# A change to a kernel

A Trainium2 kernel in raw Bass. Each change is traced through the code before it is run; then its result is given, and at the end why.

## The inputs

From the reference program:

~~~python
kernel_name = 'mk_recurrent_d1_jaxref_r8_d548a4'
~~~

The reference program's inputs, by name, type and shape:

~~~text
L0_attn_X: float32 [4, 1024, 128]
L0_attn_Wq: float32 [128, 1024]
L0_attn_Wk: float32 [128, 1024]
L0_attn_Wv: float32 [128, 1024]
L0_attn_Wpost: float32 [1024, 128]
L0_ffn_weight: float32 [128, 128]
L0_ffn_bias: float32 [128]
~~~

## The kernel

This version passes the check below. Parts that the changes do not touch are left out, as marked.

~~~python
from contextlib import ExitStack
import concourse.bass as bass
from concourse import mybir
def gated_attention_kernel(nc, x, wq, wk, wv, wpost, ffn_w, ffn_b, ident_in, neg_eye_in, out):
    F32, F32R = mybir.dt.float32, mybir.dt.float32r
    ALU, ACT, AX = mybir.AluOpType, mybir.ActivationFunctionType, mybir.AxisListType
    P = 128
    B, S, D = x.shape
    HD = wq.shape[1]
    DH = 64
    HP = HD // (2 * DH)
    NP = B * HP
    NT = B * S // P
    KT = S // P
    HALF = 512
    NS = 2 * NP
    QT = HALF // P
    NB = S // P
# ... lines 19 to 25 stand in the diff
    def extras(s, r):
        n, half = s // 2, s % 2
        before, behind = [], []
        if half == 0:
            if n + 1 < NP and r < 2:
                before.append(("qk"[r], n + 1, 0))
# ... lines 32 to 34 left out
            if r == 3 and n > 0:
                before.append(("ffn", n - 1))
        else:
            if n + 1 < NP and r == 0:
                before.append(("v", n + 1, 0))
# ... lines 40 to 44 left out
        if r == 2 - half and s > 0:
            before.append(("den", s - 1))
        if r == 2 and half == 1:
            before.append(("quant", n))
        return before, behind
    def fills(s, r):
        if s == 0 and r < 2:
            return [(1, 4 * r + i) for i in range(4)]
        at = (s + 1, 2 * r + 4) if r < 2 else (s + 2, 2 * r - 4)
        return [(at[0], at[1] + i) for i in (0, 1)] if at[0] < NS else []
    FILLS = [("v", 0, 0), ("v", 0, 1), ("turn", 0)]
    for s in range(NS):
        for r in range(4):
            for part in extras(s, r):
                FILLS += part
# ... lines 60 to 65 stand in the diff
        sb = lambda n, s, d=F32: ctx.enter_context(nc.sbuf_tensor(n, s, d))
        sem = lambda n: ctx.enter_context(nc.semaphore(n))
        w_q, w_k, w_v = (sb(f"w_{n}", [P, HD]) for n in "qkv")
        xT = [sb(f"xTs{b}", [P, S]) for b in range(B)]
        with ExitStack() as rounded:
            sbr = lambda n, s: rounded.enter_context(nc.sbuf_tensor(n, s, F32R))
            q_hi, q_lo = ([sbr(f"{n}{z}", [P, S]) for z in (0, 1)] for n in ("q_hi", "q_lo"))
            k_hi, k_lo = ([sbr(f"{n}{z}", [P, S]) for z in (0, 1)] for n in ("k_hi", "k_lo"))
            max_rows = [sbr(f"max_rows{z}", [P, HALF]) for z in (0, 1)]
# ... lines 75 to 91 stand in the diff
        x_in = sb("x_in", [P, NB, D])
        squares = sb("squares", [P, NB, D])
# ... lines 94 to 109 stand in the diff
                flat(vals[0]), q_hi_back[1][:, :], q_lo_back[1][:, :], k_hi_back[1][:, :]]
        back += [flat(probs[k]) for k in range(KT)]
        home = back + [att[k][:, :] for k in range(HP)]
        wp = w_v[:, :].rearrange("p (h d) -> p h d", d=D)
        x_back = [rows_back[0][:, :], rows_back[1][:, :], k_lo_back[1][:, 0:HALF], k_lo_back[1][:, HALF:S], raw[0][:, :], inv[0][:, :], raw[1][:, :], inv[1][:, :]]
        TC = HALF // P
        NC = NT // TC
        scores = [ctx.enter_context(nc.psum_tensor(f"scores{u}", [P, 2, HALF], F32)) for u in (0, 1)]
        acc = ctx.enter_context(nc.psum_tensor("acc", [P, HALF], F32))
        peaks = ctx.enter_context(nc.psum_tensor("peaks", [P, 2, HALF], F32))
        extra = ctx.enter_context(nc.psum_tensor("extra", [P, HALF], F32))
        x_loaded, ident_loaded, consts_loaded = sem("x_loaded"), sem("ident_loaded"), sem("consts_loaded")
        ffn_w_loaded = sem("ffn_w_loaded")
        w0_loaded, w_loaded = sem("w0_loaded"), sem("w_loaded")
        x0_loaded = [sem(f"x0_loaded{k}") for k in (0, 1)]
        summed, means_ready, squared, centred = sem("summed"), sem("means_ready"), sem("squared"), sem("centred")
        var_summed, var_ready, root_ready = sem("var_summed"), sem("var_ready"), sem("root_ready")
        inverse_ready, refined, xn_ready = sem("inverse_ready"), sem("refined"), sem("xn_ready")
        block_maxima, block_scales, block_inverses = sem("block_maxima"), sem("block_scales"), sem("block_inverses")
        xT_ready = sem("xT_ready")
        blocks_step, unscaled, quant_step, w_quantised = sem("blocks_step"), sem("unscaled"), sem("quant_step"), sem("w_quantised")
        att_loaded = [sem(f"att_loaded{k}") for k in range(NP - HP)]
        x_loaded_back = [sem(f"x_loaded_back{c}") for c in range(NC)]
        wp_loaded, gated, gelu_done = sem("wp_loaded"), sem("gated"), sem("gelu_done")
        post_done, post_read, res_step, result_done, written = (sem(k) for k in ("post_done", "post_read", "res_step", "result_done", "written"))
        consts_set = sem("consts_set")
        first_filled = sem("first_filled")
# ... lines 137 to 143 stand in the diff
        inverted, normalised = sem("inverted"), sem("normalised")
        stored = [sem(f"stored{k}") for k in range(HP)]
        block = ctx.enter_context(nc.Block())
        N_SET = 9
        first = {("x", 0, 0): scores[0][:, 0, :], ("q", 0, 0): acc[:, :], ("k", 0, 0): extra[:, :],
                 ("x", 0, 1): scores[0][:, 1, :], ("q", 0, 1): scores[1][:, 0, :], ("k", 0, 1): scores[1][:, 1, :]}
# ... lines 150 to 154 left out
        def high_number(use):
            name, n, half = use
            return 4 * n + 1 + ("qk".index(name) + 2 * half if n == 0 else 2 * "qk".index(name) + half)
        def above(eng, s, value):
            if value > 0:
                eng.wait_ge(s, value)
        def is_filled(eng, use):
            if use in first:
                eng.wait_ge(first_filled, FIRST.index(use) + 1)
            else:
                eng.wait_ge(extra_filled, fill_number[use] + 1)
        def bank(use):
# ... lines 167 to 172 stand in the diff
                sp.dma_start(x_in[:, :, :], x[b].rearrange("(t p) d -> p t d", p=P)).then_inc(x_loaded, 16)
            for k in (0, 1):
                ts = slice(k * NB // 2, (k + 1) * NB // 2)
# ... lines 176 to 182 stand in the diff
            sp.dma_start(neg_eye[:, :], neg_eye_in).then_inc(consts_loaded, 16)
            sp.dma_start(bias[:, :], ffn_b.rearrange("(a d) -> a d", a=1).broadcast_to([P, D])).then_inc(consts_loaded, 16)
            def load_next_x(b):
                sp.wait_ge(xn_ready, 2 * b)
                load_x(b)
            def store_att(s):
                p, cols = s // 2, halves[s % 2]
                sp.wait_ge(normalised, s + 1)
                sp.dma_start(att_d[p, :, cols], att[p % HP][:, cols]).then_inc(stored[p % HP], 16)
            def load_att(p):
# ... lines 193 to 207 stand in the diff
                if half == 1 and n % HP == 4 and n // HP + 2 < B:
                    load_next_x(n // HP + 2)
                if s == NS - 3:
                    for k in range(HP):
                        sp.wait_ge(stored[k], 32 * (B - 1))
                    is_filled(sp, ("v", NP - 1, 1))
# ... lines 214 to 225 stand in the diff
            for p in range(HP, HP + 5):
                load_att(p)
            sp.wait_ge(scores_ready, KT * NS)
            for c in (0, 1):
# ... lines 230 to 232 left out
            sp.wait_ge(pv_done, KT * NS)
            sp.wait_ge(probs_summed, (KT - 1) * NS)
# ... lines 235 to 238 left out
            sp.wait_ge(normalised, NS)
            for c in range(4, NC):
                load_x_back(c)
            for c in range(NC):
                sp.wait_ge(result_done, c + 1)
                sp.dma_start(out_t[:, c * TC:(c + 1) * TC, :], xn[c // 2][:, c % 2 * TC:(c % 2 + 1) * TC, :]).then_inc(written, 16)
            sp.wait_ge(written, 16 * NC)
        @block.tensor
        def _(pe):
            mm = nc.tensor.matmul
            col = [(0, 0), (0, DH)]
            row = [(0, 0), (DH, 0)]
# ... lines 251 to 260 left out
            def project(use):
                name, n, half = use
                z, at = n % 2, (n % HP) * P
# ... lines 264 to 267 left out
                for h in (0, 1):
                    last = mm(w[own[h], :], weights[:, at + h * DH:at + (h + 1) * DH], xT[n // HP][:, halves[half]],
                              start=True, stop=True, tile_position=col[h])
                last.then_inc(filled, 1)
            def project_v(use):
                _, n, half = use
                at = (n % HP) * P
# ... lines 275 to 277 left out
                for t in range(QT):
                    for h in (0, 1):
                        tokens = half * HALF + t * P + h * DH
                        last = mm(w[own[h], t * P:(t + 1) * P], xT[n // HP][:, tokens:tokens + DH], w_v[:, at:at + P],
                                  start=True, stop=True, tile_position=col[h])
                last.then_inc(filled, 1)
            def transpose_x(use):
# ... lines 285 to 287 left out
                for t in range(QT):
                    for h in (0, 1):
                        last = mm(w[own[h], t * P:(t + 1) * P], xn[b][:, half * QT + t, own[h]], ident[:, :],
                                  start=True, stop=True, tile_position=col[h])
                last.then_inc(filled, 1)
            def sums(use):
                s = use[1]
                w, filled = fill(use)
                pe.wait_ge(probs_summed, 7 * s + 7)
                for h in (0, 1):
                    last = mm(w[own[h], :], ones[:, :], prob_sum[s % 2][:, h, :], start=True, stop=True, tile_position=col[h])
                last.then_inc(filled, 1)
            def turn(use):
                w, filled = fill(use)
                pe.wait_ge(maxima_ready, use[1] + 1)
                for h in (0, 1):
                    last = mm(w[own[h], 0:P], maxes[:, h, :], ident[:, :], start=True, stop=True, tile_position=col[h])
                last.then_inc(filled, 1)
            def turn_square(use, src):
                w, filled = fill(use)
                if use[0] == "w":
                    pe.wait_ge(w_quantised, 1)
                else:
                    is_read(pe, ("quant", use[1]))
                for h in (0, 1):
                    last = mm(w[own[h], 0:P], src[:, own[h]], ident[:, :], start=True, stop=True, tile_position=col[h])
                last.then_inc(filled, 1)
            def ffn(use):
                w, filled = fill(use)
                is_read(pe, ("turn_x", use[1]))
                for h in (0, 1):
                    last = mm(w[own[h], 0:D], quant_T[:, own[h]], ffn_wT[:, :], start=True, stop=True, tile_position=col[h])
                last.then_inc(filled, 1)
            def run(use):
                kind = use[0]
                if kind in ("q", "k"):
                    project(use)
                elif kind == "v":
                    project_v(use)
                elif kind == "x":
                    transpose_x(use)
                elif kind == "den":
                    sums(use)
                elif kind == "turn":
                    turn(use)
                elif kind == "turn_x":
                    turn_square(use, quant[use[1] % 2][:, :])
# ... lines 335 to 341 stand in the diff
                n, z = s // 2, (s // 2) % 2
                t, keys = (s % 2) * QT + f // 2, halves[f % 2]
                if s % 2 == 0 and f < 2:
                    pe.wait_ge(highs_ready, 4 * n + 3 + f)
                above(pe, peaks_read, 8 * s + f)
                for h in (0, 1):
                    last = mm(peaks[:, h, :], q_hi[z][own[h], t * P:(t + 1) * P], k_hi[z][own[h], keys],
                              start=True, stop=True, tile_position=row[h])
                last.then_inc(peaks_filled, 1)
            def score(s, j):
                z, qs, ks = (s // 2) % 2, halves[s % 2], slice(j * P, (j + 1) * P)
                if j == 0 and s == 0:
                    pe.wait_ge(peaks_read, 8)
                if j == 0 and s < 2:
# ... lines 356 to 382 stand in the diff
                keys = halves[f % 2]
                pe.wait_ge(highs_ready, 2 if f % 2 == 0 else 4)
                above(pe, peaks_read, i - 1)
                for h in (0, 1):
                    last = mm((peaks if i % 2 == 0 else scores[0])[:, h, :], q_hi[0][own[h], f // 2 * P:(f // 2 + 1) * P],
                              k_hi[0][own[h], keys], start=True, stop=True, tile_position=row[h])
                last.then_inc(peaks_filled, 1)
# ... lines 390 to 406 left out
            for s in range(NS):
                for r in range(4):
                    before, behind = extras(s, r)
# ... lines 410 to 432 left out
            def post(p, half):
                b, h = p // HP, p % HP
                for t in range(TC):
                    for i in (0, 1):
                        tokens = half * HALF + t * P + i * DH
                        last = mm(scores[b % 2][own[i], half, t * D:(t + 1) * D], home[p][:, tokens:tokens + DH], wp[:, h, :],
                                  start=(h == 0 and t == 0), stop=(h == HP - 1 and t == TC - 1), tile_position=col[i])
                if h == HP - 1:
                    last.then_inc(post_done, 1)
            pe.wait_ge(wp_loaded, 16)
            pe.wait_ge(probs_ready, KT * NS)
# ... lines 444 to 456 left out
        def _(act):
            sa = nc.scalar
            def negate_means(p):
                b, t0, nt = parts[p]
                act.wait_ge(summed, p + 1)
                sa.activation(stats[:, 5, b, t0:t0 + nt], stats[:, 0, b, t0:t0 + nt], ACT.Copy, scale=-1.0 / D).then_inc(means_ready, 1)
            def centre(p):
                b, t0, nt = parts[p]
                act.wait_ge(means_ready, p + 1)
                for t in range(t0, t0 + nt):
                    last = sa.activation(x_in[:, t, :], x_in[:, t, :], ACT.Identity, bias=stats[:, 5, b, t:t + 1])
                last.then_inc(centred, 1)
            def square(p):
                b, t0, nt = parts[p]
                act.wait_ge(centred, p + 1)
                sa.activation(squares[:, t0:t0 + nt, :], x_in[:, t0:t0 + nt, :], ACT.Square).then_inc(squared, 1)
            def root(p):
# ... lines 474 to 476 left out
                sa.activation(var, var, ACT.Identity, scale=1.0 / D, bias=eps[:, :]).then_inc(var_ready, 1)
                act.wait_ge(var_ready, p + 1)
                sa.activation(stats[:, 2, b, t0:t0 + nt], var, ACT.Sqrt).then_inc(root_ready, 1)
            def scale_rows(b, part):
                act.wait_ge(refined, 4 * part_of(b, 0) + 4)
                for t in range(4 * part, 4 * part + 4):
                    last = sa.activation(xn[b][:, t, :], x_in[:, t, :], ACT.Copy, scale=stats[:, 3, b, t:t + 1])
                last.then_inc(xn_ready, 1)
            def unscale(t):
                act.wait_ge(block_inverses, t // NB + 1)
                act.wait_ge(extra_read, number["quant", t])
                for c in range(QBK):
                    last = sa.activation(extra[:, 2 * P + c * QB:2 * P + (c + 1) * QB], xn[t // NB][:, t % NB, c * QB:(c + 1) * QB],
                                         ACT.Copy, scale=blk_inv[:, t, c:c + 1])
                last.then_inc(unscaled, 1)
            def gates(b):
                for t in range(b * NB, (b + 1) * NB):
                    is_read(act, ("ffn", t))
                sa.activation(gate[:, b * NB:(b + 1) * NB, :], gate[:, b * NB:(b + 1) * NB, :], ACT.Silu).then_inc(gated, 1)
            def gelu(p):
# ... lines 497 to 500 left out
                sa.activation(home[p], home[p], ACT.Gelu).then_inc(gelu_done, 1)
            def copy_xT(use):
                _, b, half = use
                is_filled(act, use)
                sa.copy(xT[b][:, halves[half]], bank(use)).then_inc(xT_ready, 1)
            def copy_xT_later(use):
                _, b, half = use
                is_filled(act, use)
                sa.copy(xT[b][:, halves[half]], bank(use)).then_inc(extra_read, 1)
            def high(use):
                name, n, half = use
                is_filled(act, use)
                dst = (q_hi if name == "q" else k_hi)[n % 2]
                sa.copy(dst[:, halves[half]], bank(use)).then_inc(highs_ready, 1)
            def copy_v(use):
                _, n, half = use
                is_filled(act, use)
                sa.copy(vals[n % 2][:, half * QT:(half + 1) * QT, :].rearrange("p t e -> p (t e)"), bank(use)).then_inc(extra_read, 1)
            def copy_sums(s):
                above(act, normalised, s - 1)
                is_filled(act, ("den", s))
                sa.copy(inv[s % 2][:, :], extra[:, :]).then_inc(extra_read, 1)
            def copy_square(use, dst):
                is_filled(act, use)
                sa.copy(dst[:, :], extra[:, 0:P]).then_inc(extra_read, 1)
            def copy_acc(s):
# ... lines 527 to 538 stand in the diff
                negate_means(p)
            for p in (0, 1):
                square(p)
                root(p)
            for half in (0, 1):
                copy_xT(("x", 0, half))
                for name in "qk":
                    high((name, 0, half))
            for half in (0, 1):
                copy_v(("v", 0, half))
            for s in range(NS):
                n, half = s // 2, s % 2
                ahead = n + 1 < NP
# ... lines 552 to 563 stand in the diff
                            high(("q", n + 1, 1))
                        if ahead and half == 1:
# ... lines 566 to 572 stand in the diff
                        if half == 1:
                            copy_sums(s - 1)
                        if half == 1 and n % HP in (4, 5) and later < B:
                            copy_xT_later(("x", later, n % HP - 4))
                    if r == 2:
                        if s > 0 and half == 0:
                            copy_sums(s - 1)
                        if half == 0 and n > 0:
                            copy_square(("turn_x", n - 1), quant_T)
# ... lines 582 to 606 left out
        def _(pool):
            gp = nc.gpsimd
            gp.memset(ones[:, :], 1.0).then_inc(consts_set, 1)
            gp.memset(ones_r[:, :].bitcast(F32), 1.0).then_inc(consts_set, 1)
            gp.memset(minus_r[:, :].bitcast(F32), -1.0).then_inc(consts_set, 1)
            for z in (0, 1):
                gp.memset(max_rows[z][:, :].bitcast(F32), 0.0).then_inc(consts_set, 1)
            gp.memset(maxes[:, :, :], 0.0).then_inc(consts_set, 1)
            gp.memset(maxima[:, :], 0.0).then_inc(consts_set, 1)
# ... lines 616 to 622 stand in the diff
                gp.tensor_tensor(att[p % HP][:, halves[s % 2]], raw[s % 2][:, :], inv[s % 2][:, :], ALU.mult).then_inc(normalised, 1)
            def refine(p):
                b, t0, nt = parts[p]
                var, r, t = (stats[:, k, b, t0:t0 + nt] for k in (1, 3, 4))
                pool.wait_ge(inverse_ready, p + 1)
                gp.tensor_tensor(t, r, r, ALU.mult).then_inc(refined, 1)
                pool.wait_ge(refined, 4 * p + 1)
                gp.tensor_tensor(t, t, var, ALU.mult).then_inc(refined, 1)
                pool.wait_ge(refined, 4 * p + 2)
                gp.tensor_scalar(t, t, -0.5, 1.5, ALU.mult, ALU.add).then_inc(refined, 1)
                pool.wait_ge(refined, 4 * p + 3)
                gp.tensor_tensor(r, r, t, ALU.mult).then_inc(refined, 1)
            def floor_blocks(b):
                blocks = blk_max[:, b * NB:(b + 1) * NB, :]
                pool.wait_ge(block_maxima, b + 1)
                gp.tensor_scalar(blocks, blocks, 1.0 / Q_MAX, Q_EPS, ALU.mult, ALU.max).then_inc(block_scales, 1)
            refine(0)
            refine(1)
            for s in range(NS):
                later = s // 2 // HP + 1
                for j in range(1, KT):
# ... lines 644 to 648 left out
                        if s // 2 % HP == 4 and j == 7:
                            floor_blocks(later)
                    pool.wait_ge(probs_ready, 8 * s + j + 1)
                    if j == 1 and s > 1:
# ... lines 653 to 660 stand in the diff
            normalise(NS - 1)
        @block.vector
        def _(dve):
            v = nc.vector
            def sum_rows(p):
# ... lines 666 to 670 left out
                v.tensor_reduce(stats[:, 0, b, t0:t0 + nt], x_in[:, t0:t0 + nt, :], AX.X, ALU.add).then_inc(summed, 1)
            def sum_squares(p):
                b, t0, nt = parts[p]
                dve.wait_ge(squared, p + 1)
                v.tensor_reduce(stats[:, 1, b, t0:t0 + nt], squares[:, t0:t0 + nt, :], AX.X, ALU.add).then_inc(var_summed, 1)
            def invert_root(p):
                b, t0, nt = parts[p]
                dve.wait_ge(root_ready, p + 1)
                v.reciprocal(stats[:, 3, b, t0:t0 + nt], stats[:, 2, b, t0:t0 + nt]).then_inc(inverse_ready, 1)
            def centre_first(p):
                _, t0, nt = parts[p]
                rows = x_in[:, t0:t0 + nt, :]
                dve.wait_ge(means_ready, p + 1)
                v.tensor_tensor(rows, rows, stats[:, 5, 0, t0:t0 + nt].unsqueeze(2).broadcast_to([P, nt, D]), ALU.add).then_inc(centred, 1)
            def scale_first(p):
                _, t0, nt = parts[p]
                dve.wait_ge(refined, 4 * p + 4)
                v.tensor_tensor(xn[0][:, t0:t0 + nt, :], x_in[:, t0:t0 + nt, :],
                                stats[:, 3, 0, t0:t0 + nt].unsqueeze(2).broadcast_to([P, nt, D]), ALU.mult).then_inc(xn_ready, 1)
            def block_max(b):
                dve.wait_ge(xn_ready, 2 * b + 2)
                v.tensor_reduce(blk_max[:, b * NB:(b + 1) * NB, :].rearrange("p t c -> p (t c)"),
                                xn[b][:, :, :].rearrange("p t (c q) -> p (t c) q", q=QB), AX.X, ALU.max,
                                apply_absolute_value=True).then_inc(block_maxima, 1)
            def block_inverse(b):
                ts = slice(b * NB, (b + 1) * NB)
                dve.wait_ge(block_scales, b + 1)
                v.reciprocal(blk_inv[:, ts, :], blk_max[:, ts, :]).then_inc(block_inverses, 1)
            n_blocks = [0]
            def block_step(ins):
                n_blocks[0] += 1
                ins.then_inc(blocks_step, 1)
# ... lines 703 to 709 stand in the diff
            def quantise(before, part, src, dst, q, g, tile, done_sem):
                blocked = lambda a: a.rearrange("p (c q) -> p c q", q=QB)
                spread = lambda a: a[:, tile, :].unsqueeze(2).broadcast_to([P, QBK, QB])
                word = lambda a: a.bitcast(mybir.dt.int32)
                done = [before + (0, 3, 5, 8)[part] + (part > 0 and src is not None)]
                def step(ins):
                    ins.then_inc(quant_step, 1)
                    done[0] = done[0] + 1
                    dve.wait_ge(quant_step, done[0])
                h, f = (t[:, :] for t in tmp)
                BIG = 1.5 * 2.0 ** 24
                if part == 0:
                    if src is not None:
                        step(v.tensor_tensor(blocked(q), blocked(src), spread(blk_inv), ALU.mult))
                    step(v.tensor_tensor(word(g), word(q), word(exponent[:, :]).broadcast_to([P, D]), ALU.bitwise_and))
                    step(v.tensor_scalar(h, g, 1.0, 0.0625, ALU.max, ALU.mult))
                    step(v.scalar_tensor_tensor(g, h, BIG, q, ALU.mult, ALU.add))
                elif part == 1:
                    step(v.scalar_tensor_tensor(f, h, -BIG, g, ALU.mult, ALU.add))
                    step(v.tensor_tensor(q, q, f, ALU.subtract))
                elif part == 2:
                    step(v.tensor_tensor(q, q, h, ALU.add))
                    step(v.scalar_tensor_tensor(q, q, 0.0, h, ALU.is_le, ALU.mult))
                    step(v.scalar_tensor_tensor(g, q, -2.0, f, ALU.mult, ALU.add))
                else:
                    v.tensor_tensor(blocked(dst), blocked(g), spread(blk_max), ALU.mult).then_inc(done_sem, 1)
# ... lines 736 to 740 left out
            def gate_argument(t):
                is_filled(dve, ("ffn", t))
                v.tensor_tensor(gate[:, t, :], extra[:, 0:D], bias[:, :], ALU.add).then_inc(extra_read, 1)
# ... lines 744 to 750 left out
            def reduce_peaks(s, f):
# ... lines 752 to 754 left out
                v.tensor_reduce(half_maxes[:, :, f // 2, f % 2], peaks[:, :, :], AX.X, ALU.max).then_inc(peaks_read, 1)
            def join_maxima(s):
                dve.wait_ge(peaks_read, 8 * s + 8)
                joined = maxes[:, :, 0:QT] if s == 0 else maxima[:, 0:2 * QT].rearrange("p (h t) -> p h t", h=2)
                v.tensor_reduce(joined, half_maxes[:, :, :, :], AX.X, ALU.max).then_inc(maxima_ready, 1)
            def turn_squares(s):
                dve.wait_ge(maxima_ready, s + 1)
                above(dve, max_stored, 16 * (s - 1))
                v.transpose(turned[:, :], maxima[:, :]).then_inc(maxima_turned, 1)
            def spread_first_rows():
                is_filled(dve, ("turn", 0))
                v.tensor_tensor(first_rows[:, :].rearrange("r (k p) -> r k p", k=QT),
                                extra[:, 0:P].unsqueeze(1).broadcast_to([P, QT, P]),
                                neg_eye[:, :].unsqueeze(2).broadcast_to([P, QT, P]), ALU.mult).then_inc(extra_read, 1)
            def invert(s, c):
                if c == 0:
                    is_read(dve, ("den", s))
                cols = slice(c * P, (c + 1) * P)
                v.reciprocal(inv[s % 2][:, cols], inv[s % 2][:, cols]).then_inc(inverted, 1)
            def first_reduce(i):
                f = FIRST_PEAKS[i]
# ... lines 776 to 786 stand in the diff
                centre_first(p)
            for p in (0, 1):
                sum_squares(p)
            for p in (0, 1):
                invert_root(p)
            for p in (0, 1):
                scale_first(p)
# ... lines 794 to 800 stand in the diff
            low(("q", 0, 1))
            low(("k", 0, 1))
            for i in range(1, 8):
# ... lines 804 to 807 left out
            for s in range(NS):
                n, half = s // 2, s % 2
                ahead, later = n + 1 < NP, n // HP + 1
                even = half == 0 and ahead
                for r in range(4):
                    todo = fills(s, r)
                    for at in todo[:1]:
                        reduce_peaks(*at)
                    if r == 1 and even:
# ... lines 817 to 824 stand in the diff
                        reduce_peaks(*at)
                    if r == 1 and s > 0 and s + 1 < NS:
                        join_maxima(s + 1)
# ... lines 828 to 831 left out
                    if r == 1 and s > 0 and s + 1 < NS:
                        turn_squares(s + 1)
                    for at in todo[2:]:
                        reduce_peaks(*at)
                    if r == 1 and s == 0:
                        join_maxima(1)
# ... lines 838 to 845 stand in the diff
                        block_inverse(0)
                    if later < B:
                        if half == 0 and r == 3 and n % HP == 2:
# ... lines 849 to 859 left out
            def result(c):
                b, half = c // 2, c % 2
                rows = xn[b][:, half * TC:(half + 1) * TC, :]
                as_rows = lambda a: a.rearrange("p (t d) -> p t d", d=D)
                dve.wait_ge(post_done, c + 1)
                v.tensor_tensor(rows, as_rows(scores[b % 2][:, half, :]), rows, ALU.add).then_inc(post_read, 1)
                dve.wait_ge(post_read, c + 1)
                dve.wait_ge(gated, b + 1)
                v.tensor_tensor(rows, rows, gate[:, c * TC:(c + 1) * TC, :], ALU.mult).then_inc(res_step, 1)
# ... lines 869 to 876 stand in the diff
                invert(NS - 1, c)
            gate_argument(NP - 1)
            for c in range(2, NC):
                result(c)
_INS = ["L0_attn_X", "L0_attn_Wq", "L0_attn_Wk", "L0_attn_Wv", "L0_attn_Wpost", "L0_ffn_weight", "L0_ffn_bias"]
def kernel(**inputs):
# ... lines 883 to 887 left out
    def add(name, a):
        arrays[name] = a
        args.append(nc.dram_tensor(name, a.shape, mybir.dt.from_np(a.dtype), kind="ExternalInput").ap())
# ... lines 891 to 893 left out
    add("neg_identity", -np.tile(np.eye(64, 4, dtype=np.float32), (2, 1)))
# ... lines 895 to 898 left out
~~~

## The check

Each version is built for the chip and then run in the instruction-level simulator with its race detector on. The run must end, and the outputs must be finite and agree with the reference within bounds. A version can fail by a data race, a semaphore race, a deadlock, NaN or inf, wrong values, a read of memory that it has not written, or a refusal by the build. The simulator fills memory that was never written with NaN and refuses most reads of bytes that still belong to an earlier tile.

## Change 1, to the kernel above

~~~diff
--- before.py
+++ after.py
@@ -19,7 +19,9 @@
     QBK = 4
     SQ = 32
     LN_EPS, Q_EPS, Q_MAX, QB = 1e-5, 1e-30, 7.5, 32
-    max_d = nc.dram_tensor("max_scratch", (1, P // SQ, SQ, SQ), F32, kind="Internal").ap()
+    max_d = nc.dram_tensor("max_scratch", (2 * (HALF // P), P // SQ, SQ), F32, kind="Internal").ap()
+    sum_d = nc.dram_tensor("sum_scratch", (2, HALF), F32, kind="Internal").ap()
+    inv_d = nc.dram_tensor("inv_scratch", (2, HALF), F32, kind="Internal").ap()
     att_d = nc.dram_tensor("att_scratch", (NP, P, S), F32, kind="Internal").ap()
     x_t = x.rearrange("b (t p) d -> p (b t) d", p=P)
     out_t = out.rearrange("b (t p) d -> p (b t) d", p=P)
@@ -60,6 +62,14 @@
     FILLS += [("den", NS - 1), ("turn_x", NP - 1), ("ffn", NP - 1)]
     number = {use: i for i, use in enumerate(FILLS)}
     fill_number = {use: i for i, use in enumerate(u for u in FILLS if u[0] != "quant")}
+    def by_vector(s, j):
+        return s > 0 and j % 2 == 0
+    def order(s):
+        return [j if s == 0 else j ^ 1 for j in range(KT)]
+    def exps_until(s, j):
+        return KT * s + order(s).index(j) + 1
+    def subtractions_until(s, j):
+        return KT // 2 * (s - 1) + j // 2 + 1
     own = [slice(0, DH), slice(DH, P)]
     halves = (slice(0, HALF), slice(HALF, S))
     with ExitStack() as ctx:
@@ -75,17 +85,19 @@
         q_hi_back, q_lo_back, k_hi_back = ([sb(f"{n}_back{z}", [P, S]) for z in (0, 1)] for n in ("q_hi", "q_lo", "k_hi"))
         k_lo_back = [sb(f"k_lo_back{z}", [P, S]) for z in (0, 1)]
         rows_back = [sb(f"rows_back{z}", [P, HALF]) for z in (0, 1)]
-        first_rows = sb("first_rows", [P, HALF], F32R)
         maxima, turned = sb("maxima", [P, SQ]), sb("turned", [P, SQ])
         ones_r, minus_r = sb("ones_r", [P, P], F32R), sb("minus_r", [P, P], F32R)
         vals = [sb(f"vals{z}", [P, KT, P]) for z in (0, 1)]
         probs = [sb(f"probs{k}", [P, 2, HALF]) for k in range(KT)]
         prob_sum = [sb(f"prob_sum{z}", [P, 2, HALF]) for z in (0, 1)]
-        raw = [sb(f"raw{z}", [P, HALF]) for z in (0, 1)]
+        with ExitStack() as early:
+            first_rows = early.enter_context(nc.sbuf_tensor("first_rows", [P, HALF], F32R))
+        raw = [sb(f"raw{z}", [P, HALF]) for z in (1, 0)][::-1]
+        max_rep = [sb(f"max_rep{z}", [P, 2, HALF]) for z in (0, 1)]
+        sums_flat = sb("sums_flat", [P, 2 * HALF // P])
         inv = [sb(f"inv_sum{z}", [P, HALF]) for z in (0, 1)]
         att = [sb(f"att{k}", [P, S]) for k in range(HP)]
         half_maxes = sb("half_maxes", [P, 2, QT, 2])
-        maxes = sb("maxes", [P, 2, DH])
         ident = sb("ident2", [P, P])
         ones = sb("ones", [P, DH])
         neg_eye = sb("neg_eye", [P, QT])
@@ -94,16 +106,16 @@
         xn = [sb(f"xn{b}", [P, NB, D]) for b in range(B)]
         stats = sb("stats", [P, 6, B, NB])
         eps, spare = sb("eps", [P, 1]), sb("spare", [P, 1])
-        ffn_in = sb("ffn_in", [P, D])
         exponent = sb("exponent", [P, 1])
         quant = [sb(f"quant{z}", [P, D]) for z in (0, 1)]
         tmp = [sb(f"quant_tmp{k}", [P, D]) for k in (0, 1)]
         blk_max, blk_inv = sb("blk_max", [P, NT + 1, QBK]), sb("blk_inv", [P, NT + 1, QBK])
-        ffn_wq = sb("ffn_wq", [P, D])
         ffn_wT = sb("ffn_wT", [P, D])
         quant_T = sb("quant_T", [P, D])
         bias = sb("bias", [P, D])
         gate = sb("gate", [P, NT, D])
+        ffn_in, ffn_wq = gate[:, NT - 1, :], gate[:, NT - 2, :]
+        maxes = gate[:, NT - 3, :].rearrange("p (h t) -> p h t", h=2)
         flat = lambda a: a[:, :, :].rearrange("p a b -> p (a b)")
         back = [flat(x_in), flat(squares), xT[0][:, :], xT[1][:, :], xT[2][:, :], xT[3][:, :], w_q[:, :], w_k[:, :],
                 q_hi_back[0][:, :], q_lo_back[0][:, :], k_hi_back[0][:, :], k_lo_back[0][:, :],
@@ -137,7 +149,10 @@
         extra_filled, extra_read = sem("extra_filled"), sem("extra_read")
         peaks_filled, peaks_read = sem("peaks_filled"), sem("peaks_read")
         maxima_ready, maxima_turned = sem("maxima_ready"), sem("maxima_turned")
-        max_stored, max_loaded = sem("max_stored"), sem("max_loaded")
+        max_stored, max_loaded, rep_loaded = sem("max_stored"), sem("max_loaded"), sem("rep_loaded")
+        subtracted = sem("subtracted")
+        sums_stored, sums_loaded = sem("sums_stored"), sem("sums_loaded")
+        flat_inverted, inv_stored, inv_loaded = sem("flat_inverted"), sem("inv_stored"), sem("inv_loaded")
         highs_ready, lows_ready = sem("highs_ready"), sem("lows_ready")
         scores_ready, probs_ready, probs_summed = sem("scores_ready"), sem("probs_ready"), sem("probs_summed")
         pv_done, acc_read = sem("pv_done"), sem("acc_read")
@@ -167,6 +182,8 @@
             return first.get(use, extra[:, :])
         def is_read(eng, use):
             eng.wait_ge(extra_read, number[use] + 1)
+        def inverted_in_place(s):
+            return s >= NS - 2
         @block.sync
         def _(sp):
             def load_x(b):
@@ -176,7 +193,7 @@
                 sp.dma_start(x_in[:, ts, :], x[0].rearrange("(t p) d -> p t d", p=P)[:, ts, :]).then_inc(x0_loaded[k], 16)
             for w, src in ((w_q, wq), (w_k, wk), (w_v, wv)):
                 sp.dma_start(w[:, 0:P], src[:, 0:P]).then_inc(w0_loaded, 16)
-            sp.dma_start(ffn_in[:, :], ffn_w).then_inc(ffn_w_loaded, 16)
+            sp.dma_start(ffn_in, ffn_w).then_inc(ffn_w_loaded, 16)
             sp.dma_start(ident[:, :], ident_in).then_inc(ident_loaded, 16)
             for w, src in ((w_q, wq), (w_k, wk), (w_v, wv)):
                 sp.dma_start(w[:, P:HD], src[:, P:HD]).then_inc(w_loaded, 16)
@@ -193,15 +210,37 @@
                 sp.dma_start(home[p], att_d[p, :, :]).then_inc(att_loaded[p], 16)
             def load_x_back(c):
                 sp.dma_start(x_back[c].rearrange("p (t d) -> p t d", d=D), x_t[:, c * TC:(c + 1) * TC, :]).then_inc(x_loaded_back[c], 16)
-            def turn_maxima(s):
+            def store_maxima(s):
                 sp.wait_ge(maxima_turned, s)
                 above(sp, max_loaded, 32 * (s - 1))
-                sp.dma_start(max_d.rearrange("a g c q -> (a g c) q"), turned[:, :]).then_inc(max_stored, 16)
-                sp.wait_ge(max_stored, 16 * s)
+                above(sp, rep_loaded, 16 * (s - 1))
+                for g in range(P // SQ):
+                    sp.dma_start(max_d[:, g, :], turned[g * SQ:g * SQ + 2 * QT, :]).then_inc(max_stored, 16)
+            def load_maxima(s):
+                sp.wait_ge(max_stored, 16 * (P // SQ) * s)
                 above(sp, scores_ready, KT * (s - 1))
                 for h in (0, 1):
-                    row = max_rows[s % 2][h * DH:h * DH + 1, :].bitcast(F32).rearrange("p (t g q) -> p t g q", t=QT, q=SQ)
-                    sp.dma_start(row, max_d[:, :, h * QT:(h + 1) * QT, :].rearrange("a g t q -> a t g q")).then_inc(max_loaded, 16)
+                    sp.dma_start(max_rows[s % 2][h * DH:h * DH + 1, :].bitcast(F32),
+                                 max_d[h * QT:(h + 1) * QT, :, :].rearrange("(a t) g q -> a (t g q)", a=1)).then_inc(max_loaded, 16)
+                above(sp, subtracted, KT // 2 * (s - 2))
+                sp.dma_start(max_rep[s % 2][:, :, :].rearrange("p h q -> p (h q)"),
+                             max_d.rearrange("(a c) g q -> a (c g q)", a=1).broadcast_to([P, 2 * HALF])).then_inc(rep_loaded, 16)
+            def store_sums(s):
+                is_read(sp, ("den", s))
+                above(sp, sums_loaded, 16 * s)
+                for h in (0, 1):
+                    sp.dma_start(sum_d[h:h + 1, :], inv[s % 2][h * DH:h * DH + 1, :]).then_inc(sums_stored, 16)
+            def load_sums(s):
+                sp.wait_ge(sums_stored, 32 * (s + 1))
+                above(sp, inv_stored, 16 * s)
+                sp.dma_start(sums_flat[:, :], sum_d.rearrange("h (a b) -> (h a) b", b=2 * HALF // P)).then_inc(sums_loaded, 16)
+            def spread_inverse(s):
+                sp.wait_ge(flat_inverted, s + 1)
+                above(sp, inv_loaded, 32 * s)
+                sp.dma_start(inv_d.rearrange("h (a b) -> (h a) b", b=2 * HALF // P), sums_flat[:, :]).then_inc(inv_stored, 16)
+                sp.wait_ge(inv_stored, 16 * (s + 1))
+                for h in (0, 1):
+                    sp.dma_start(inv[s % 2][own[h], :], inv_d[h:h + 1, :].broadcast_to([DH, HALF])).then_inc(inv_loaded, 16)
             load_next_x(1)
             for s in range(NS - 1):
                 n, half = s // 2, s % 2
@@ -214,12 +253,23 @@
                     sp.wait_ge(var_summed, part_of(B - 1, 0) + 1)
                     for p in range(HP // 2):
                         load_att(p)
-                turn_maxima(s + 1)
+                if s > 1 and not inverted_in_place(s - 2):
+                    spread_inverse(s - 2)
+                summed_already = half == 1
+                if s > 0 and summed_already and not inverted_in_place(s - 1):
+                    store_sums(s - 1)
+                store_maxima(s + 1)
+                load_maxima(s + 1)
+                if s > 0 and not summed_already and not inverted_in_place(s - 1):
+                    store_sums(s - 1)
+                if s > 0 and not inverted_in_place(s - 1):
+                    load_sums(s - 1)
                 if s == NS - 3:
                     for p in range(HP // 2, HP):
                         load_att(p)
                 if 1 < s < 2 * (NP - HP) + 2:
                     store_att(s - 2)
+            spread_inverse(NS - 3)
             sp.dma_start(wp, wpost.rearrange("(h p) d -> p h d", p=P)).then_inc(wp_loaded, 16)
             sp.wait_ge(scores_ready, KT * (NS - 2))
             sp.wait_ge(pv_done, KT * (NS - 2))
@@ -335,7 +385,7 @@
                 elif kind == "quant":
                     pass
                 elif kind == "w":
-                    turn_square(use, ffn_wq[:, :])
+                    turn_square(use, ffn_wq)
                 else:
                     ffn(use)
             def peak(s, f):
@@ -356,27 +406,35 @@
                     pe.wait_ge(lows_ready, 4)
                 elif j == 0:
                     is_read(pe, ("k", s // 2, 1))
-                above(pe, probs_ready, 8 * s + j - 1)
+                last_s, last_j = (s, j - 2) if j > 1 else (s - 1, KT - 2 + j)
+                if last_s >= 0 and by_vector(last_s, last_j):
+                    pe.wait_ge(subtracted, subtractions_until(last_s, last_j))
+                elif last_s >= 0:
+                    pe.wait_ge(probs_ready, exps_until(last_s, last_j))
                 w = scores[j % 2]
-                for left, right, begins in ((k_hi, q_hi, True), (k_hi, q_lo, False), (k_lo, q_hi, False)):
+                products = ((k_hi, q_hi), (k_hi, q_lo), (k_lo, q_hi))
+                for i, (left, right) in enumerate(products):
                     for h in (0, 1):
-                        mm(w[:, h, :], left[z][own[h], ks], right[z][own[h], qs], start=begins, stop=False, tile_position=row[h])
-                if j == 0 and s == 0:
-                    is_read(pe, ("turn", 0))
-                elif j == 0:
-                    pe.wait_ge(max_loaded, 32 * s)
-                sign, rows = (minus_r, max_rows[s % 2]) if s > 0 else (ones_r, first_rows)
-                for h in (0, 1):
-                    last = mm(w[:, h, :], sign[own[h], :], rows[own[h], :], start=False, stop=True, tile_position=row[h])
+                        last = mm(w[:, h, :], left[z][own[h], ks], right[z][own[h], qs], start=(i == 0),
+                                  stop=(i == 2 and by_vector(s, j)), tile_position=row[h])
+                if not by_vector(s, j):
+                    if s == 0 and j == 0:
+                        is_read(pe, ("turn", 0))
+                    elif s > 0 and j == 1:
+                        pe.wait_ge(max_loaded, 32 * s)
+                    sign, rows = (minus_r, max_rows[s % 2]) if s > 0 else (ones_r, first_rows)
+                    for h in (0, 1):
+                        last = mm(w[:, h, :], sign[own[h], :], rows[own[h], :], start=False, stop=True, tile_position=row[h])
                 last.then_inc(scores_ready, 1)
-            def weigh(s, j):
-                if j == 0:
+            def weigh(s, k):
+                j = order(s)[k]
+                if k == 0:
                     above(pe, acc_read, s)
                     is_read(pe, ("v", s // 2, 1))
-                pe.wait_ge(probs_ready, 8 * s + j + 1)
+                pe.wait_ge(probs_ready, 8 * s + k + 1)
                 for h in (0, 1):
                     last = mm(acc[own[h], :], vals[(s // 2) % 2][:, j, own[h]], probs[j][:, h, :],
-                              start=(j == 0), stop=(j == KT - 1), tile_position=col[h])
+                              start=(k == 0), stop=(k == KT - 1), tile_position=col[h])
                 last.then_inc(pv_done, 1)
             def first_peak(i):
                 f = FIRST_PEAKS[i]
@@ -527,12 +585,19 @@
                 act.wait_ge(pv_done, 8 * s + 8)
                 above(act, normalised, s - 1)
                 sa.copy(raw[s % 2][:, :], acc[:, :]).then_inc(acc_read, 1)
-            def exps(s, j):
-                act.wait_ge(scores_ready, 8 * s + j + 1)
-                if s > 0:
-                    act.wait_ge(pv_done, 8 * (s - 1) + j + 1)
-                    act.wait_ge(probs_summed, 7 * (s - 1) + max(1, j))
-                sa.activation(probs[j][:, :, :], scores[j % 2][:, :, :], ACT.Exp, scale=DH ** -0.5).then_inc(probs_ready, 1)
+            def exps(s, k):
+                j = order(s)[k]
+                if by_vector(s, j):
+                    act.wait_ge(subtracted, subtractions_until(s, j))
+                    src = probs[j]
+                else:
+                    act.wait_ge(scores_ready, 8 * s + j + 1)
+                    src = scores[j % 2]
+                    if s > 0:
+                        before = order(s - 1).index(j)
+                        act.wait_ge(pv_done, 8 * (s - 1) + before + 1)
+                        act.wait_ge(probs_summed, 7 * (s - 1) + max(1, before))
+                sa.activation(probs[j][:, :, :], src[:, :, :], ACT.Exp, scale=DH ** -0.5).then_inc(probs_ready, 1)
             act.wait_ge(consts_set, N_SET)
             sa.activation(spare[:, :], eps[:, :], ACT.Sqrt)
             for p in (0, 1):
@@ -552,12 +617,17 @@
                 later = n // HP + 1
                 for r in range(4):
                     exps(s, 2 * r)
-                    exps(s, 2 * r + 1)
+                    if s == 0:
+                        exps(s, 2 * r + 1)
+                    if r == 0 and ahead and half == 0:
+                        high(("q", n + 1, 0))
+                    if r == 0 and ahead and half == 1:
+                        copy_v(("v", n + 1, 0))
+                    if r == 1 and ahead and half == 0:
+                        high(("k", n + 1, 0))
+                    if s > 0:
+                        exps(s, 2 * r + 1)
                     if r == 0:
-                        if ahead and half == 0:
-                            high(("q", n + 1, 0))
-                        if ahead and half == 1:
-                            copy_v(("v", n + 1, 0))
                         if s > 0:
                             copy_acc(s - 1)
                         if ahead and half == 0:
@@ -566,7 +636,6 @@
                             copy_v(("v", n + 1, 1))
                     if r == 1:
                         if ahead and half == 0:
-                            high(("k", n + 1, 0))
                             high(("k", n + 1, 1))
                         if half == 1 and n == 0:
                             copy_square(("w",), ffn_wT)
@@ -616,7 +685,10 @@
             gp.memset(exponent[:, :].bitcast(mybir.dt.int32), 0x7F800000).then_inc(consts_set, 1)
             gp.memset(eps[:, :], LN_EPS).then_inc(consts_set, 1)
             def normalise(s):
-                pool.wait_ge(inverted, 4 * s + 4)
+                if inverted_in_place(s):
+                    pool.wait_ge(inverted, 4 * (s - NS + 2) + 4)
+                else:
+                    pool.wait_ge(inv_loaded, 32 * (s + 1))
                 pool.wait_ge(acc_read, s + 1)
                 p = s // 2
                 above(pool, stored[p % HP], 32 * (p // HP))
@@ -653,8 +725,8 @@
                         is_filled(pool, ("den", s - 2))
                     if j > 1:
                         pool.wait_ge(probs_summed, 7 * s + j - 1)
-                    before = probs[0] if j == 1 else prob_sum[s % 2]
-                    gp.tensor_tensor(prob_sum[s % 2][:, :, :], before[:, :, :], probs[j][:, :, :], ALU.add).then_inc(probs_summed, 1)
+                    before = probs[order(s)[0]] if j == 1 else prob_sum[s % 2]
+                    gp.tensor_tensor(prob_sum[s % 2][:, :, :], before[:, :, :], probs[order(s)[j]][:, :, :], ALU.add).then_inc(probs_summed, 1)
                     if j == (7, 5)[s % 2] and s > 1:
                         normalise(s - 2)
             normalise(NS - 2)
@@ -703,7 +775,7 @@
                 dve.wait_ge(blocks_step, n_blocks[0])
             def blocks_w():
                 dve.wait_ge(ffn_w_loaded, 16)
-                block_step(v.tensor_reduce(blk_max[:, NT, :], ffn_in[:, :].rearrange("p (c q) -> p c q", q=QB), AX.X, ALU.max,
+                block_step(v.tensor_reduce(blk_max[:, NT, :], ffn_in.rearrange("p (c q) -> p c q", q=QB), AX.X, ALU.max,
                                            apply_absolute_value=True))
                 block_step(v.tensor_scalar(blk_max[:, NT, :], blk_max[:, NT, :], 1.0 / Q_MAX, Q_EPS, ALU.mult, ALU.max))
                 block_step(v.reciprocal(blk_inv[:, NT, :], blk_max[:, NT, :]))
@@ -776,11 +848,17 @@
                 dve.wait_ge(peaks_filled, i + 1)
                 v.tensor_reduce(half_maxes[:, :, f // 2, f % 2], (peaks if i % 2 == 0 else scores[0])[:, :, :], AX.X, ALU.max
                                 ).then_inc(peaks_read, 1)
-            INVERTED_AMID = (((2, 0),), (), (), ((1, 0),)), (((2, 1),), ((2, 3),), (), ())
-            INVERTED_BEHIND = (((2, 1),), ((2, 2),), ((2, 3),), ()), (((2, 2),), (), (), ())
-            def invert_if_any(s, c):
-                if s >= 0:
-                    invert(s, c)
+            def subtract_maxima(s, j):
+                if j == 0:
+                    dve.wait_ge(rep_loaded, 16 * s)
+                dve.wait_ge(scores_ready, 8 * s + j + 1)
+                before = order(s - 1).index(j)
+                dve.wait_ge(pv_done, 8 * (s - 1) + before + 1)
+                dve.wait_ge(probs_summed, 7 * (s - 1) + max(1, before))
+                v.tensor_tensor(probs[j][:, :, :], scores[j % 2][:, :, :], max_rep[s % 2][:, :, :], ALU.subtract).then_inc(subtracted, 1)
+            def invert_flat(s):
+                dve.wait_ge(sums_loaded, 16 * (s + 1))
+                v.reciprocal(sums_flat[:, :], sums_flat[:, :]).then_inc(flat_inverted, 1)
             for p in (0, 1):
                 sum_rows(p)
             for p in (0, 1):
@@ -794,7 +872,7 @@
             blocks_w()
             dve.wait_ge(consts_set, N_SET)
             for part in range(4):
-                quantise(0, part, ffn_in[:, :], ffn_wq[:, :], ffn_wT[:, :], quant_T[:, :], NT, w_quantised)
+                quantise(0, part, ffn_in, ffn_wq, ffn_wT[:, :], quant_T[:, :], NT, w_quantised)
             low(("q", 0, 0))
             low(("k", 0, 0))
             first_reduce(0)
@@ -817,8 +895,8 @@
                         low(("q", n + 1, 1))
                     if r == 2 and even:
                         low(("k", n + 1, 1))
-                    for at in INVERTED_AMID[half][r]:
-                        invert_if_any(s - at[0], at[1])
+                    if s > 0:
+                        subtract_maxima(s, 2 * r)
                     if r > 1 and half == 1:
                         quantise_tile(n, 2 * r - 4)
                     for at in todo[1:2]:
@@ -838,8 +916,11 @@
                         turn_squares(1)
                     if r > 1 and half == 1:
                         quantise_tile(n, 2 * r - 3)
-                    for at in INVERTED_BEHIND[half][r]:
-                        invert_if_any(s - at[0], at[1])
+                    if r == 0 and s > 1 and not inverted_in_place(s - 2):
+                        invert_flat(s - 2)
+                    if r == 2 and s == NS - 1:
+                        for c in range(4):
+                            invert(NS - 2, c)
                     if s == 0 and r == 3:
                         block_max(0)
                     if s == 1 and r == 0:
@@ -869,8 +950,6 @@
                 dve.wait_ge(res_step, c + 1)
                 dve.wait_ge(x_loaded_back[c], 16)
                 v.tensor_tensor(rows, rows, as_rows(x_back[c]), ALU.add).then_inc(result_done, 1)
-            for c in range(4):
-                invert(NS - 2, c)
             for c in (0, 1):
                 result(c)
             for c in range(4):
~~~

### Trace

1. Hunks in order.
- DRAM: `max_d` becomes (8, 4, 32); `sum_d`, `inv_d` are new, (2, 512).
- Helpers `by_vector`, `order`, `exps_until`, `subtractions_until`.
- SBUF: `first_rows` is freed and `raw[1]` takes its bytes; `max_rep` (2 × 4096 B) and `sums_flat` [128, 8] are new; `ffn_in`, `ffn_wq`, `maxes` become views of `gate`.
- New semaphores: `rep_loaded`, `subtracted`, `sums_stored`, `sums_loaded`, `flat_inverted`, `inv_stored`, `inv_loaded`.
- SP: `turn_maxima` splits into `store_maxima` (four DMAs) and `load_maxima`; `store_sums`, `load_sums`, `spread_inverse` are new.
- PE: `score` skips the max matmul for even j at s > 0; `weigh` follows `order`.
- ACT: `exps` runs in place on `probs[j]` for even j; three copies move.
- Pool: `normalise` waits on `inv_loaded`; sums follow `order`.
- DVE: `subtract_maxima`, `invert_flat`; `invert(NS - 2, c)` moves into the loop.

2. `max_stored`, incremented in `store_maxima`. Before the change one DMA per step added 16, so the count after step s was 16·s. Now `for g in range(P // SQ)` issues four DMAs, each `.then_inc(max_stored, 16)`: 64 per step. `load_maxima` was updated: `16 * (P // SQ) * s` gives 64, 128, 192. That wait names the full count and protects `max_d`.

3. The other waiter on `max_stored` is unchanged, in `turn_squares`: `above(dve, max_stored, 16 * (s - 1))`, then `v.transpose(turned[:, :], maxima[:, :])`. It guards the overwrite of `turned` against the previous step's store reading it.
- s = 1: value 0, no wait.
- s = 2: waits for 16. The stores of step 1 are four DMAs in flight together, bringing the count to 64. The value 16 is a quarter of that.
- s = 3: 32, needed 128. s = 4: 48, needed 192. s = 5: 64, needed 256.
Does 16 name one DMA? The Trainium skill, "DMA: Bandwidth & Descriptors", states that completion is not FIFO per issuing engine, and that with several DMAs in flight on one semaphore an intermediate count can be filled by any of them. Each store has 8 partitions, so k = 8 and the sequencer posts the other 8 at once; two issues already make 16. The wait for 16 can be met by increments of g = 0, 1, 2 or 3.

4. Is the wait at s = 2 already covered by an earlier DVE wait? SP waits for `max_stored` ≥ 64 in `load_maxima(1)`, then issues the load behind `rep_loaded`. DVE calls `turn_squares(s + 1)` at `r == 1 and s > 0`, so `turn_squares(2)` sits at s = 1, r = 1. Before it, at s = 1, r = 0, DVE runs `subtract_maxima(1, 0)`, with `dve.wait_ge(rep_loaded, 16 * s)` = 16. That DMA is issued after SP saw 64. So when DVE reaches the wait for 16, all four stores of step 1 are known complete. In general `turn_squares(s + 1)` follows the wait `rep_loaded` ≥ 16·s, which follows `max_stored` ≥ 64·s. The stale constant is redundant, and the write to `turned` is ordered by `rep_loaded`. The suspicion of step 3 does not become a data race; whether the detector objects to a redundant intermediate wait, the Trainium skill does not say. Such waits are ordered after all increments up to 64·s, and stores of step s+1 wait for `maxima_turned` s+1.

5. `max_d` layout. After the 32×32 block transpose, `turned[32g + c, q]` = `maxima[32g + q, c]`, c = 4h + t. `max_d[c, g, q]` flattened per head as (t g q) gives token 128t + 32g + q; `max_rep` gets (h, token), matching `scores[:, h, :]`. Overwrite of `max_d` waits on `max_loaded` 32(s−1) and `rep_loaded` 16(s−1), both full counts.

6. `max_rep[s % 2]` is last read by step s−2; the subtractions through it total 4(s−2), which is `KT // 2 * (s - 2)`. At s = 3: 4, closed by that line.

7. Score banks. `score(s, j)` waits for the reader of j−2 on the same parity: s = 1, j = 0 waits on `exps_until(0, 6)` = 7; j = 1 on 8; j = 2 on `subtracted` 1; j = 3 on `exps_until(1, 1)` = 9, the first exp of step 1. Even j reads by DVE and odd j reads by ACT use different tensors, hence different banks. The exp at k = 0 needs score j = 1 (`scores_ready` 8s+2); the PE loop calling `score` and `weigh` is left out.

8. `probs[j]`. The subtraction waits on `pv_done` 8(s−1)+before+1 and `probs_summed` 7(s−1)+max(1, before); Pool's add number i reads `order[i]`, and add 1 reads `order[0]`. For s = 2, j = 0: before = 1, waits 10 and 8. Right.

9. Sums round trip. `store_sums(s)` waits on the read of ("den", s). For odd s it comes before `store_maxima(s + 1)`; den s−1 is filled at r = 1, not dependent on maxima s+1. For even s it comes after. `invert_flat(s - 2)` at r = 0 needs `load_sums(s - 2)` from SP trip s−1; `spread_inverse(s - 2)` opens trip s, and `max_rep` for step s came in trip s−1, so no cycle. `sums_flat` reload waits on `inv_stored` 16·s. `inv[s % 2]` is overwritten after `flat_inverted`, which follows `sums_stored` 32(s+1). `copy_sums(s)` waits `normalised` s−1, which follows `inv_loaded`. With NS = 64: the loop ends at s = 62, spreading 60 and loading 61; `invert_flat(61)` runs at s = 63 and `spread_inverse(61)` follows the loop. `inverted` counts 4 and 8 for 62 and 63, as Pool expects. `invert(62)` at s = 63, r = 2 follows den 62 at r = 1.

10. Aliases. `raw[1]` is first written by `copy_acc(1)` after `pv_done` 16, well after step 0's reads of `first_rows`; `first_rows` is read as float32r while `raw[1]` is written as float32 under another name, the pattern of `rows_back`, and the float32r reads precede those writes. Gate rows 31, 30, 29 hold `ffn_in`, `ffn_wq`, `maxes` (128 columns as 2 × 64); `gate_argument` writes them at the end, after the extra chain has passed ("w",) and ("turn", 0). Each row is overwritten whole before `gates` reads it.

11. Space: +8192 `max_rep`, +32, −2048, −3 × 512: growth 4640 B per partition. The total by printed lines is large (weights 12K, xT 16K, rounded 36K, probs 32K, att 32K, xn 16K, gate 16K, vals 8K, prob_sum 8K, max_rep 8K, x_in and squares 8K, raw and inv 8K, small about 5.5K): near 205.5 KiB against about 208; small tensors: 128+128+512+512+32+64+512+256+16+768+12+1024+1024+1056+1536 = 7580 B; 200 KiB + 7580 = 212380 B, below about 208 KiB.

12. Weighing. No certain fault follows. The riskiest access is the transpose into `turned` under the stale `16 * (s - 1)`, closed by `dve.wait_ge(rep_loaded, 16 * s)`; a semaphore complaint there is the main risk, then the space margin of a few hundred bytes. The forecast is a pass.

Verdict before the run: it passes the check (chance of passing: 57 in 100).

### Result

The version passed the check.

## Why change 1 passed

A near version failed with a data race:

~~~text
RaceCondition: Single-core race (core 0)
READ(inv_sum0) without proper synchronization with prior op WRITE(inv_sum0) which is DVE instruction #1446, but this READ is only synchronized with DVE instructions through #1441.
Prior Instruction I-19855 : DVE Reciprocal wait:S[extra_read]>=352 out=[dt.float32@inv_sum0_set:[[512, 128], [1, 128]]] in=[dt.float32@inv_sum0_set:[[512, 128], [1, 128]]]  update:S[inverted]++1
Current Instruction I-16266 :  PL TensorTensor wait:S[stored7]>=96 out=[dt.float32@att7_set:[[1024, 128], [1, 512]]] in=[dt.float32@raw0_set:[[512, 128], [1, 512]], dt.float32@inv_sum0_set:[[512, 128], [1, 512]]] op=AluOpType.mult  update:S[normalised]++1
~~~

From that version to this one:

~~~diff
--- before.py
+++ after.py
@@ -951,6 +951,4 @@
                 dve.wait_ge(x_loaded_back[c], 16)
                 v.tensor_tensor(rows, rows, as_rows(x_back[c]), ALU.add).then_inc(result_done, 1)
-            for c in range(4):
-                invert(NS - 2, c)
             for c in (0, 1):
                 result(c)
~~~

The rule comes from the code: `normalise` waits for exact counts of `inverted`, so each in-place inversion must run once. With NS = 64, `pool.wait_ge(inverted, 4 * (s - NS + 2) + 4)` gives 4 for s = 62 and 8 for s = 63. The change moves `invert(NS - 2, c)` into the loop under `r == 2 and s == NS - 1` and deletes the copy after the loop. Count 4 therefore follows the last reciprocal on `inv_sum0` before Pool reads it.

The near version kept both copies. In its message I-16266 is `normalise(NS - 2)`: `att7`, `raw0`, `inv_sum0`, and `stored7` at 32 × 3 = 96. Its wait for 4 was met by the in-loop pass. DVE #1441 lies after that pass: Pool's last wait on `probs_ready` also orders it behind `subtract_maxima(NS - 1, 6)`, which DVE runs at r = 3. I-19855 (#1446) is the first reciprocal of the leftover copy: it carries the `extra_read` wait that `invert` makes only at `c == 0`, it comes after the in-loop pass that the wait for 4 covers, and `invert(NS - 1, c)` writes `inv_sum1`. It writes the first 128 columns of `inv_sum0` again, and no wait orders it against Pool's read. The copy would also invert the sums back, and would bring `inverted` to 8 before `invert(NS - 1, c)`.

The passing version keeps `above(dve, max_stored, 16 * (s - 1))`, too small now that each step adds 64. The write to `turned` is protected by `dve.wait_ge(rep_loaded, 16 * s)`, whose DMA is issued after SP's full wait in `load_maxima`.

The trace in hindsight. The forecast was right. Step 9 decided it with "`inverted` counts 4 and 8", the count the near version broke; step 4 closed the stale `max_stored` wait through `rep_loaded`. Step 11 is false in "small about 5.5K" and "near 205.5 KiB": the small tensors take 7580 B and the total is 212380 B, 207.4 KiB, as its own byte sum shows. Step 7 rested on the left-out PE loop, step 10 partly on left-out `gate_argument` calls, and steps 10 and 11 on freed tensors' bytes being reused. The result settles both doubts of step 12: the detector accepted the redundant wait and the build found space. Behaviour on the chip is not run.

To carry over. When a block that increments a counting semaphore is moved, check that the old copy is gone, and recount the increments that precede each wait on that semaphore. When the number of DMAs per step changes, recount every waiter and name the wait that covers any stale constant.
